# Spreading the expert-weight splitting over more slots of the attention pipeline, with the first expert's load moved behind it

A Trainium2 kernel in raw Bass, reviewed for correctness before it was run.

## The reference

~~~python
import numpy as np
import jax
import jax.numpy as jnp
def _softmax(x, axis=-1):
    return jax.nn.softmax(x, axis=axis)
def _gelu(x):
    return jax.nn.gelu(x, approximate=True)
def _silu(x):
    return jax.nn.silu(x)
def _sigmoid(x):
    return jax.nn.sigmoid(x)
def _layernorm(x, axis=-1, eps=1e-05):
    m = jnp.mean(x, axis=axis, keepdims=True)
    v = jnp.var(x, axis=axis, keepdims=True)
    return (x - m) / jnp.sqrt(v + eps)
def _scatter_add(tgt, idx, src, axis=0):
    return tgt.at[idx].add(src)
def _segment_sum(src, seg, n):
    return jax.ops.segment_sum(src, seg, n)
kernel_name = 'mk_conv_attn_hybrid_d2_conv_nchw1024_r4_29b6e8'
def setup_inputs(seed: int=0):
    np.random.seed(seed)
    _w = jnp.asarray
    def _rec_inputs():
        import jax
        import jax.numpy as jnp
        _gk = jax.random.key(seed)
        x = -0.0003957 + 1 * jax.random.normal(jax.random.fold_in(_gk, 1), (16, 256, 14, 14), jnp.float32)
        return x
    x = _rec_inputs()
    def _L0_conv_setup():
        import jax, jax.numpy as jnp
        import numpy as np
        EPS = 1e-05
        def _conv(x, w, b, stride, pad):
            y = jax.lax.conv_general_dilated(x, w, window_strides=(stride, stride), padding=[(pad, pad), (pad, pad)], dimension_numbers=('NCHW', 'OIHW', 'NCHW'))
            return y + b.reshape(1, -1, 1, 1)
        def _bn(x, gamma, beta):
            mean = jnp.mean(x, axis=(0, 2, 3), keepdims=True)
            var = jnp.var(x, axis=(0, 2, 3), keepdims=True)
            xn = (x - mean) * jax.lax.rsqrt(var + EPS)
            return gamma.reshape(1, -1, 1, 1) * xn + beta.reshape(1, -1, 1, 1)
        key = jax.random.key(seed)
        ks = jax.random.split(key, 8)
        N, Cin, H, W = (16, 256, 14, 14)
        P = 64
        Cout = P * 4
        def kaiming(k, shape):
            fan_in = shape[1] * shape[2] * shape[3]
            return jax.random.normal(k, shape, jnp.float32) * np.float32(np.sqrt(2.0 / fan_in))
        return {'x': jax.random.normal(ks[0], (N, Cin, H, W), jnp.float32), 'w1': kaiming(ks[1], (P, Cin, 1, 1)), 'b1': jnp.zeros((P,), jnp.float32), 'g1': jnp.ones((P,), jnp.float32), 'be1': jnp.zeros((P,), jnp.float32), 'w2': kaiming(ks[2], (P, P, 3, 3)), 'b2': jnp.zeros((P,), jnp.float32), 'g2': jnp.ones((P,), jnp.float32), 'be2': jnp.zeros((P,), jnp.float32), 'w3': kaiming(ks[3], (Cout, P, 1, 1)), 'b3': jnp.zeros((Cout,), jnp.float32), 'g3': jnp.ones((Cout,), jnp.float32), 'be3': jnp.zeros((Cout,), jnp.float32), 'residual_scale': jnp.zeros((1,), jnp.float32)}
    _L0_conv_all = _L0_conv_setup()
    _L0_conv_in = {k: v for k, v in _L0_conv_all.items() if k in ('w1', 'b1', 'g1', 'be1', 'w2', 'b2', 'g2', 'be2', 'w3', 'b3', 'g3', 'be3', 'residual_scale')}
    del _L0_conv_all
    def _L1_attn_setup():
        import jax, jax.numpy as jnp
        import numpy as np
        HEADS = 16
        DIM_HEAD = 16
        SCALE = DIM_HEAD ** (-0.5)
        key = jax.random.key(seed)
        k1, k2, k3 = jax.random.split(key, 3)
        B, N, D = (4, 2048, 256)
        inner = HEADS * DIM_HEAD
        x = jax.random.normal(k1, (B, N, D), dtype=jnp.float32)
        w_qkv = jax.random.normal(k2, (D, 3 * inner), dtype=jnp.float32) * D ** (-0.5)
        w_out = jax.random.normal(k3, (inner, D), dtype=jnp.float32) * inner ** (-0.5)
        b_out = jnp.zeros((D,), dtype=jnp.float32)
        return {'x': x, 'w_qkv': w_qkv, 'w_out': w_out, 'b_out': b_out}
    _L1_attn_all = _L1_attn_setup()
    _L1_attn_in = {k: v for k, v in _L1_attn_all.items() if k in ('w_qkv', 'w_out', 'b_out')}
    del _L1_attn_all
    def _L1_ffn_setup():
        import jax, jax.numpy as jnp
        import numpy as np
        TOP_K = 2
        key = jax.random.key(seed)
        ks = jax.random.split(key, 7)
        E, D, F = (8, 256, 1024)
        B, S = (4, 512)
        s_in = 1.0 / np.sqrt(D)
        s_ff = 1.0 / np.sqrt(F)
        return {'x': jax.random.normal(ks[0], (B, S, D), jnp.float32), 'gate_w': jax.random.normal(ks[1], (D, E), jnp.float32) * s_in, 'gate_b': jax.random.normal(ks[2], (E,), jnp.float32) * 0.01, 'w1': jax.random.normal(ks[3], (E, D, F), jnp.float32) * s_in, 'b1': jax.random.normal(ks[4], (E, F), jnp.float32) * 0.01, 'w2': jax.random.normal(ks[5], (E, F, D), jnp.float32) * s_ff, 'b2': jax.random.normal(ks[6], (E, D), jnp.float32) * 0.01}
    _L1_ffn_all = _L1_ffn_setup()
    _L1_ffn_in = {k: v for k, v in _L1_ffn_all.items() if k in ('gate_w', 'gate_b', 'w1', 'b1', 'w2', 'b2')}
    del _L1_ffn_all
    return {'x': x, 'L0_conv_w1': _L0_conv_in['w1'], 'L0_conv_b1': _L0_conv_in['b1'], 'L0_conv_g1': _L0_conv_in['g1'], 'L0_conv_be1': _L0_conv_in['be1'], 'L0_conv_w2': _L0_conv_in['w2'], 'L0_conv_b2': _L0_conv_in['b2'], 'L0_conv_g2': _L0_conv_in['g2'], 'L0_conv_be2': _L0_conv_in['be2'], 'L0_conv_w3': _L0_conv_in['w3'], 'L0_conv_b3': _L0_conv_in['b3'], 'L0_conv_g3': _L0_conv_in['g3'], 'L0_conv_be3': _L0_conv_in['be3'], 'L0_conv_residual_scale': _L0_conv_in['residual_scale'], 'L1_attn_w_qkv': _L1_attn_in['w_qkv'], 'L1_attn_w_out': _L1_attn_in['w_out'], 'L1_attn_b_out': _L1_attn_in['b_out'], 'L1_ffn_gate_w': _L1_ffn_in['gate_w'], 'L1_ffn_gate_b': _L1_ffn_in['gate_b'], 'L1_ffn_w1': _L1_ffn_in['w1'], 'L1_ffn_b1': _L1_ffn_in['b1'], 'L1_ffn_w2': _L1_ffn_in['w2'], 'L1_ffn_b2': _L1_ffn_in['b2']}
def reference(x, L0_conv_w1, L0_conv_b1, L0_conv_g1, L0_conv_be1, L0_conv_w2, L0_conv_b2, L0_conv_g2, L0_conv_be2, L0_conv_w3, L0_conv_b3, L0_conv_g3, L0_conv_be3, L0_conv_residual_scale, L1_attn_w_qkv, L1_attn_w_out, L1_attn_b_out, L1_ffn_gate_w, L1_ffn_gate_b, L1_ffn_w1, L1_ffn_b1, L1_ffn_w2, L1_ffn_b2):
    import jax
    import jax.numpy as jnp
    def _L0_conv_ref(x, w1, b1, g1, be1, w2, b2, g2, be2, w3, b3, g3, be3, residual_scale):
        import jax, jax.numpy as jnp
        import numpy as np
        EPS = 1e-05
        def _conv(x, w, b, stride, pad):
            y = jax.lax.conv_general_dilated(x, w, window_strides=(stride, stride), padding=[(pad, pad), (pad, pad)], dimension_numbers=('NCHW', 'OIHW', 'NCHW'))
            return y + b.reshape(1, -1, 1, 1)
        def _bn(x, gamma, beta):
            mean = jnp.mean(x, axis=(0, 2, 3), keepdims=True)
            var = jnp.var(x, axis=(0, 2, 3), keepdims=True)
            xn = (x - mean) * jax.lax.rsqrt(var + EPS)
            return gamma.reshape(1, -1, 1, 1) * xn + beta.reshape(1, -1, 1, 1)
        out = jax.nn.relu(_bn(_conv(x, w1, b1, 1, 0), g1, be1))
        out = jax.nn.relu(_bn(_conv(out, w2, b2, 1, 1), g2, be2))
        out = _bn(_conv(out, w3, b3, 1, 0), g3, be3)
        out = jax.nn.softplus(residual_scale)[0] * out
        out = x + out
        return jax.nn.relu(out)
    def _L1_attn_ref(x, w_qkv, w_out, b_out):
        import jax, jax.numpy as jnp
        import numpy as np
        HEADS = 16
        DIM_HEAD = 16
        SCALE = DIM_HEAD ** (-0.5)
        B, N, D = x.shape
        h, d = (HEADS, DIM_HEAD)
        qkv = x @ w_qkv
        q, k, v = jnp.split(qkv, 3, axis=-1)
        def to_heads(t):
            return t.reshape(B, N, h, d).transpose(0, 2, 1, 3).reshape(B * h, N, d)
        q, k, v = map(to_heads, (q, k, v))
        q = jax.nn.softmax(q * SCALE, axis=-1)
        k = jax.nn.softmax(k, axis=-2)
        context = jnp.einsum('bnd,bne->bde', q, k)
        out = jnp.einsum('bde,bnd->bne', context, v)
        out = out.reshape(B, h, N, d).transpose(0, 2, 1, 3).reshape(B, N, h * d)
        return out @ w_out + b_out
    def _L1_ffn_ref(x, gate_w, gate_b, w1, b1, w2, b2):
        import jax, jax.numpy as jnp
        import numpy as np
        TOP_K = 2
        B, S, D = x.shape
        E = gate_b.shape[0]
        flat = x.reshape(-1, D)
        T = flat.shape[0]
        logits = flat @ gate_w + gate_b
        probs = jax.nn.softmax(logits, axis=-1)
        top_p, top_i = jax.lax.top_k(probs, TOP_K)
        top_w = top_p / (jnp.sum(top_p, axis=-1, keepdims=True) + 1e-09)
        rows = jnp.arange(T)[:, None]
        comb = jnp.zeros((T, E), dtype=flat.dtype).at[rows, top_i].add(top_w)
        out = jnp.zeros_like(flat)
        for e in range(E):
            h = jax.nn.gelu(flat @ w1[e] + b1[e], approximate=False)
            y = h @ w2[e] + b2[e]
            out = out + comb[:, e:e + 1] * y
        return out.reshape(B, S, D)
    def _gn(v, G=32, eps=1e-05):
        B_, C_, H_, W_ = v.shape
        g = v.reshape(B_, G, C_ // G, H_, W_)
        m = jnp.mean(g, axis=(2, 3, 4), keepdims=True)
        s = jnp.var(g, axis=(2, 3, 4), keepdims=True)
        return ((g - m) / jnp.sqrt(s + eps)).reshape(v.shape)
    def _ln_c(v, eps=1e-06):
        m = jnp.mean(v, axis=1, keepdims=True)
        s = jnp.var(v, axis=1, keepdims=True)
        return (v - m) / jnp.sqrt(s + eps)
    def _ln_t(v, eps=1e-05):
        m = jnp.mean(v, axis=-1, keepdims=True)
        s = jnp.var(v, axis=-1, keepdims=True)
        return (v - m) / jnp.sqrt(s + eps)
    def _to_tokens(v):
        B_, C_, H_, W_ = v.shape
        return v.reshape(B_, C_, H_ * W_).transpose(0, 2, 1)
    def _from_tokens(t, like):
        B_, C_, H_, W_ = like.shape
        return t.transpose(0, 2, 1).reshape(B_, C_, H_, W_)
    x = _L0_conv_ref(x, L0_conv_w1, L0_conv_b1, L0_conv_g1, L0_conv_be1, L0_conv_w2, L0_conv_b2, L0_conv_g2, L0_conv_be2, L0_conv_w3, L0_conv_b3, L0_conv_g3, L0_conv_be3, L0_conv_residual_scale)
    t = _to_tokens(x)
    t = t + _L1_attn_ref(_ln_t(t), L1_attn_w_qkv, L1_attn_w_out, L1_attn_b_out)
    t = t + _L1_ffn_ref(_ln_t(t), L1_ffn_gate_w, L1_ffn_gate_b, L1_ffn_w1, L1_ffn_b1, L1_ffn_w2, L1_ffn_b2)
    x = _from_tokens(t, x)
    return x
_drawn_inputs = setup_inputs
def setup_inputs(seed=0):
    import zlib
    import numpy as np
    out = dict(_drawn_inputs(seed))
    spreads = {'L0_conv_b1': (0.0, 0.8),
     'L0_conv_g1': (1.0, 0.2),
     'L0_conv_be1': (0.0, 0.1),
     'L0_conv_b2': (0.0, 0.8),
     'L0_conv_g2': (1.0, 0.2),
     'L0_conv_be2': (0.0, 0.1),
     'L0_conv_b3': (0.0, 0.8),
     'L0_conv_g3': (1.0, 0.2),
     'L0_conv_be3': (0.0, 0.1),
     'L1_attn_b_out': (0.0, 0.1)}
    factors = {'L1_ffn_b1': 8.0, 'L1_ffn_b2': 7.712}
    for name, (base, spread) in spreads.items():
        noise = np.random.default_rng([zlib.crc32(name.encode()), seed]).standard_normal(out[name].shape)
        drawn = base * np.exp(spread * noise) if base else spread * noise
        out[name] = jnp.asarray(drawn.astype(out[name].dtype))
    for name, factor in factors.items():
        out[name] = (out[name] * factor).astype(out[name].dtype)
    return out
~~~

## The kernel before

This version passed the check below.

Parts that the change does not touch are left out, as marked.

~~~python
from contextlib import ExitStack
import concourse.bass as bass
from concourse import mybir
F32 = mybir.dt.float32
I32 = mybir.dt.int32
FR = mybir.dt.float32r
U32 = mybir.dt.uint32
ALU = mybir.AluOpType
ACT = mybir.ActivationFunctionType
X = mybir.AxisListType.X
B, C, HW, SIDE = 16, 256, 196, 14
TOKENS = B * HW
MID = 64
HALF = HW // 2
TILES = B * 2
CHUNKS = 8
CW = 2 * HW
HEADS, DH = 16, 16
E, FF = 8, 1024
BN_EPS = LN_EPS = 1e-5
COLS = -(-TOKENS // 128)
NONE = E * COLS
ROW = C + E
SLOTS = (2 * TOKENS - E) // 128 + E
W1HI, W1LO, W2HI, W2LO = 0, 2 * FF, 4 * FF, 6 * FF
WSET = 8 * FF
BSET = FF + C
UNITS = 2 * E
UW = 2 * FF
EARLY = 2
LAG = {"in": 0, "norm": 1, "qkv": 2, "soft": 3, "ctx": 4, "out": 5, "norm2": 6}
STEPS = {
    "in": {"vec": ["mix0", "mix1"], "act": ["relu0", "relu1", "keep"], "pe": ["turn"]},
    "norm": {"vec": ["stat0", "stat1", "agg0", "agg1"], "act": ["norm0", "norm1", "xT"], "pe": ["xT"], "pool": ["bias"]},
    "qkv": {"pe": ["v", "q", "k"]},
    "soft": {"vec": ["kmax", "kneg", "qmax", "qsub", "qsum", "qrec", "krec"],
             "act": ["v", "kexp0", "kexp1", "qexp", "kT"], "pe": ["kT"], "pool": ["q"]},
    "ctx": {"vec": ["ctx0", "ctx1"], "act": ["proj"], "pe": ["ctx", "proj"]},
    "out": {"vec": ["add"], "pe": ["out"]},
    "norm2": {"vec": ["stat0", "stat1", "agg0", "agg1"], "act": ["norm0", "norm1", "xT"], "pe": ["xT", "logits"]},
    "root": {"vec": ["eps", "seed", "guess"] + [f"newton{k}{m}" for k in range(3) for m in range(3)] + ["shift"]},
    "route": {"vec": ["bias", "max", "sub", "sum", "rec", "prob", "top0", "top1", "top2", "top3",
                      "at0", "at1", "at2", "at3", "den", "atf", "denr", "one1", "one2", "both", "run0", "comb",
                      "run1", "scale", "run2", "run3", "pos", "pos1", "pos2", "slot1", "slot2", "slots",
                      "column", "row", "places"],
              "act": ["exp"], "pe": ["rank"]},
}
ROUTE_LAG = 8
SLOTS_A = B + 9
HOT_LAG = 11
POOL_HALVES = 14
RING = 6
def after(stage, engine, name, i):
    steps = STEPS[stage][engine]
    return i * len(steps) + steps.index(name) + 1
def moe_block(nc, x, w1t, w2t, w3t, norms, res_scale, wqkv, wout, bout, gate_w, gate_b, ew1, ew2, eb, out):
    split_w = nc.dram_tensor("split_weights", [E, 128, 2, 2 * UW], F32, kind="Internal").ap()
    norm_rows = nc.dram_tensor("normalised_rows", [TOKENS + 128, ROW], F32, kind="Internal").ap()
    ctx = ExitStack()
    with ctx:
        def sb(name, shape, dt=F32):
            return ctx.enter_context(nc.sbuf_tensor(name, shape, dt))
        def sem(name):
            return ctx.enter_context(nc.semaphore(name))
        img = sb("img", [128, B, 4 * HW])
        vecs = sb("vecs", [128, 3, 3, 2])
        bst = sb("bst", [128, 2, CHUNKS, 6])
        bmv = sb("bmv", [128, 2, 2])
        bn = sb("bn", [128, 8, 2])
        rs = sb("rs", [128, 6])
        coef = sb("coef", [128, 3, 2, 2])
        wq = sb("wq", [128, 2, 3 * C])
        wo = sb("wo", [128, 2, C])
        bo2 = sb("bo2", [HALF, 2, C])
        gw = sb("gw", [128, 2, E])
        gb = sb("gb", [HALF, 4, E])
        ident = sb("ident", [128, 128])
        ones = sb("ones", [HALF, 128])
        upper = sb("upper", [HALF, HALF])
        heads = sb("heads", [128, 128])
        iotf = sb("iotf", [128, NONE])
        expert_id = sb("expert_id", [HALF, 4, E])
        expert_row = sb("expert_row", [HALF, 4, E])
        tokid_i = sb("tokid_i", [HALF, TILES], I32)
        tokid = sb("tokid", [HALF, TILES])
        xT = sb("xT", [128, 2, 2, HW])
        stt = sb("stt", [HALF, 2, 2, 2, 6])
        mv = sb("mv", [HALF, 2, 2, 2, 2])
        sm = sb("sm", [HALF, 2, 4, 2, 2])
        qr = sb("qr", [HALF, 2, 3, 2 * HEADS])
        kx = sb("kx", [128, 2, 4, 2])
        lg = sb("lg", [HALF, 2, 4, E])
        rt = sb("rt", [HALF, 12, 4, E])
        rv = sb("rv", [HALF, 2, 8, 4])
# ... lines 95 to 126 left out
        with ExitStack() as scope:
            def mem(name, shape, dt=F32):
                return scope.enter_context(nc.sbuf_tensor(name, shape, dt))
# ... lines 130 to 139 left out
            padrow = scope.enter_context(nc.sbuf_tensor("padrow", [128, ROW], F32))
        with ExitStack() as scope:
            def mem(name, shape):
                return scope.enter_context(nc.sbuf_tensor(name, shape, F32))
# ... lines 144 to 162 left out
        ps = ctx.enter_context(nc.psum_tensor("ps", [128, 8, 512], F32))
# ... lines 164 to 181 left out
        S = {st: {en: sem(f"{st}_steps_of_{en}") for en in STEPS[st]} for st in STEPS}
# ... lines 183 to 239 left out
                if between:
                    between()
        @block.sync
        def _(sp):
            for q in range(4):
                for k in range(2):
                    sp.dma_start(img[:, 4 * q:4 * q + 4, k * HW:(k + 1) * HW],
                                 x[4 * q:4 * q + 4, k * 128:(k + 1) * 128, :].rearrange("b p n -> p b n")
                                 ).then_inc(s_x[q], 16)
            sp.dma_start(vecs[:, :, :, :], norms).then_inc(s_wc, 16)
            for h in range(2):
                part = slice(h * MID, (h + 1) * MID)
                sp.dma_start(w2s[part, :, :], w2t.rearrange("y x i o -> i (y x) o")).then_inc(s_wc, 16)
                sp.dma_start(w3s[part, :], w3t).then_inc(s_wc, 16)
            sp.dma_start(rs[:, 0:1], res_scale.rearrange("(a b) -> a b", a=1).to_broadcast([128, 1])).then_inc(s_wc, 16)
            def rest_made(u):
                if u < EARLY:
                    sp.wait_ge(s_lo, u + 1)
                else:
                    sp.wait_ge(s_lo_vec, u - EARLY + 1)
            def load_matrix(u):
                if u >= 2:
                    rest_made(u - 2)
                src = ew1[u // 2] if u % 2 == 0 else ew2[u // 2]
                sp.dma_start(raw[u % 2].rearrange("p (k f) -> p k f", k=2 if u % 2 == 0 else 8),
                             src.rearrange("(k p) f -> p k f", p=128)).then_inc(s_raw[u % 2], 16)
            def store_parts(u):
                sp.wait_ge(s_hi, u + 1)
                rest_made(u)
                sp.dma_start(split_w[u // 2, :, u % 2, :],
                             wset[:, (u % 2) * 3 * UW + UW:(u % 2 + 1) * 3 * UW].bitcast(F32)).then_inc(s_split[u % 2], 16)
            load_matrix(0)
            load_matrix(1)
            sp.dma_start(wq[:, :, :], wqkv.rearrange("(k p) n -> p k n", p=128)).then_inc(s_wa, 16)
            sp.dma_start(wo[:, :, :], wout.rearrange("(k p) n -> p k n", p=128)).then_inc(s_wa, 16)
            sp.dma_start(gw[:, :, :], gate_w.rearrange("(k p) n -> p k n", p=128)).then_inc(s_wa, 16)
            for j in range(2):
                sp.dma_start(bo2[:, j, :], bout.rearrange("(a n) -> a n", a=1).to_broadcast([HALF, C])).then_inc(s_wa, 16)
            for j in range(4):
                sp.dma_start(gb[:, j, :], gate_b.rearrange("(a n) -> a n", a=1).to_broadcast([HALF, E])).then_inc(s_wa, 16)
            def load_part(e, n):
                p, w = e % 2, WSET // WPARTS
                if n or e:
                    sp.wait_ge(s_w, LOAD_E * e + 16 * n)
                if n < WPARTS:
                    sp.dma_start(wset[:, p * WSET + n * w:p * WSET + (n + 1) * w].bitcast(F32),
                                 split_w[e].rearrange("p m n -> p (m n)")[:, n * w:(n + 1) * w]).then_inc(s_w, 16)
                else:
                    sp.dma_start(bset[:, p * BSET:(p + 1) * BSET],
                                 eb[e:e + 1, :].to_broadcast([128, BSET])).then_inc(s_w, 16)
            def load_expert(e):
                for n in range(WPARTS + 1):
                    load_part(e, n)
            sp.wait_ge(s_const, NCONST)
            sp.dma_start(norm_rows[TOKENS:TOKENS + 128, :], padrow[:, :]).then_inc(s_padw, 16)
            sp.dma_start(out[TOKENS:TOKENS + 128, :], padrow[:, 0:C]).then_inc(s_padw, 16)
            def split_step(u):
                store_parts(u)
                if u + 2 < UNITS:
                    load_matrix(u + 2)
            for u in range(EARLY):
                split_step(u)
            for n in range(SLOTS_A):
                if n + EARLY < UNITS:
                    split_step(n + EARLY)
                i = n - LAG["out"]
                if 0 <= i < B:
                    wait_for(sp, "out", "vec", "add", i)
                    sp.dma_start(out[i * HW:(i + 1) * HW, :].rearrange("(j p) d -> p j d", p=HALF),
                                 img[0:HALF, i, 0:2 * C].rearrange("p (j d) -> p j d", j=2)).then_inc(s_res, 16)
                if n > ROUTE_LAG and n % 2:
                    g = (n - ROUTE_LAG) // 2
                    wait_for(sp, "route", "vec", "scale", g)
                    wait_for(sp, "norm2", "act", "norm1", 2 * g + 1)
                    at = (2 * g) % RING
                    sp.dma_start(norm_rows[2 * g * HW:(2 * g + 2) * HW, :].rearrange("(j p) d -> p j d", p=HALF),
                                 rows[:, at:at + 2, :, :].rearrange("p i j d -> p (i j) d")
                                 ).then_inc(s_rows[g % (RING // 2)], 16)
                if n == UNITS - EARLY:
                    for a in range(2):
                        sp.wait_ge(s_split[a], 16 * UNITS // 2)
                if UNITS - EARLY <= n <= UNITS - EARLY + WPARTS:
                    load_part(0, n - UNITS + EARLY)
            load_expert(1)
            sp.wait_ge(s_tab, TAB_STEPS)
            ends = [sp.value_load(last_tile[0:1, e - 2:e - 1], min_val=1, max_val=SLOTS) for e in range(2, E)]
            for e in range(2, E):
                sp.wait_ge(s_y1, ends[e - 2])
                load_expert(e)
        @block.gpsimd
        def _(pool):
            count = [0]
            def built(ins):
                ins.then_inc(s_const, 1)
                count[0] += 1
                pool.wait_ge(s_const, count[0])
            built(pool.memset(pad[:, :].bitcast(F32), 0.0))
            for t, v in ((ident, 0.0), (ones, 1.0), (upper, 1.0), (heads, 1.0), (padrow, 0.0)):
                built(pool.memset(t[:, :], v))
            built(pool.memset(run[:, :, :, :], 0.0))
            built(pool.memset(lt[:, :, :], 1.0))
            built(pool.iota(tokid_i[:, :], pattern=[[HALF, TILES]], base=1, channel_multiplier=1))
            built(pool.iota(iot, pattern=[[1, NONE]], base=0, channel_multiplier=0))
            built(pool.affine_select(out=ident[:, :], in_=ident[:, :], compare_op=ALU.not_equal, fill=1.0,
                                     base=0, pattern=[[-1, 128]], channel_multiplier=1))
            built(pool.affine_select(out=upper[:, :], in_=upper[:, :], compare_op=ALU.is_gt, fill=0.0,
                                     base=0, pattern=[[1, HALF]], channel_multiplier=-1))
            hv = heads[:, :].rearrange("p (h d) -> p h d", d=DH)
            built(pool.affine_select(out=hv, in_=hv, compare_op=ALU.is_ge, fill=0.0,
                                     base=0, pattern=[[-DH, 8], [0, DH]], channel_multiplier=1))
            built(pool.affine_select(out=hv, in_=hv, compare_op=ALU.is_ge, fill=0.0,
                                     base=DH - 1, pattern=[[DH, 8], [0, DH]], channel_multiplier=-1))
            built(pool.affine_select(out=lt[:, :, :], in_=lt[:, :, :], compare_op=ALU.is_ge, fill=0.0,
                                     base=0, pattern=[[1, E], [-1, E]], channel_multiplier=0))
            built(pool.iota(cnti[:, :], pattern=[[0, E]], base=TOKENS + 1, channel_multiplier=1))
            built(pool.tensor_copy(spare[:, :], cnti[:, 0:1]))
            built(pool.tensor_copy(tokid[:, :], tokid_i[:, :]))
            built(pool.tensor_copy(iotf[:, :], iot))
            built(pool.memset(table[:, :], 0.0))
            for j in range(4):
                built(pool.tensor_copy(expert_id[:, j, :], iot[0:HALF, 0:E]))
            for j in range(4):
                built(pool.tensor_scalar(expert_row[:, j, :], expert_id[:, j, :], float(128 * COLS), None, ALU.mult))
            assert count[0] == NCONST
            def split_rest(u):
                a = u % 2
                pool.wait_ge(s_hi, u + 1)
                pool.tensor_tensor(part_lo[a], raw[a], part_hi[a].bitcast(F32), ALU.subtract).then_inc(s_lo, 1)
            pool.wait_ge(s_wh, 2)
            pool.tensor_tensor(w2c[:, :, 1, :], w2s[:, :, :], w2c[:, :, 0, :].bitcast(F32),
                               ALU.subtract).then_inc(s_wl, 1)
            pool.tensor_tensor(w3l[:, :], w3s[:, :], w3h[:, :].bitcast(F32), ALU.subtract).then_inc(s_wl, 1)
            pool.wait_ge(s_pl, CHUNKS)
            for u in range(EARLY):
                split_rest(u)
            def norm_bias(i):
                wait_for(pool, "norm", "act", "norm1", i)
                t = img[0:HALF, i, 0:2 * C]
                pool.tensor_tensor(t, t, bo2[:, :, :].rearrange("p j d -> p (j d)"), ALU.add).then_inc(S["norm"]["pool"], 1)
            def soft_q(i):
                p = i % 2
                wait_for(pool, "soft", "vec", "qrec", i)
                wait_for(pool, "ctx", "pe", "ctx", i - 2)
                pool.tensor_tensor(qn[:, p, :].rearrange("p (g d) -> p g d", d=DH),
                                   qe[:, p, :].rearrange("p (g d) -> p g d", d=DH),
                                   qr[:, p, 2, :].unsqueeze(2).to_broadcast([HALF, 2 * HEADS, DH]),
                                   ALU.mult).then_inc(S["soft"]["pool"], 1)
            pool.wait_ge(s_wa, 9 * 16)
            for n in range(SLOTS_A):
                if 0 <= n - HOT_LAG < POOL_HALVES:
                    hot_cols(pool, n - HOT_LAG)
# ... lines 391 to 429 left out
        def _(act):
            def split_leading(u):
                a = u % 2
                act.wait_ge(s_raw[a], 16 * (u // 2 + 1))
# ... lines 434 to 442 left out
            for u in range(2):
                split_leading(u)
            def apply(layer, c):
                if layer or c >= 2:
# ... lines 447 to 471 left out
                p = i % 2
                for k in range(2):
                    wait_for(act, "in", "vec", f"mix{k}", i)
                    act.activation(tc[:, p, k, :], tc[:, p, k, :], ACT.Relu,
                                   bias=coef[:, 2, 1, k:k + 1]).then_inc(S["in"]["act"], 1)
            def in_keep(i):
                wait_for(act, "in", "pe", "turn", i)
                act.copy(img[0:HALF, i, 0:2 * C], psT[0:HALF, :]).then_inc(S["in"]["act"], 1)
            def normalise(stage, which, i, n, out):
                act.wait_ge(S["root"]["vec"], n * len(STEPS["root"]["vec"]))
                for j in range(2):
                    act.activation(out[j], img[0:HALF, i, j * C:(j + 1) * C], ACT.Identity,
                                   scale=sm[:, n % 2, 1, which, j:j + 1],
                                   bias=sm[:, n % 2, 3, which, j:j + 1]).then_inc(S[stage]["act"], 1)
            def norm_norm(i, n):
                wait_for(act, "norm", "pe", "xT", i - 2)
                normalise("norm", 0, i, n, [xh[:, i % 2, j, :] for j in range(2)])
            def norm2_norm(i, n):
                if i >= RING:
                    g = (i - RING) // 2
                    act.wait_ge(s_rows[g % (RING // 2)], 16 * (g // (RING // 2) + 1))
                normalise("norm2", 1, i, n, [rows[:, i % RING, j, 0:C] for j in range(2)])
            def norm_xT(i):
                wait_for(act, "norm", "pe", "xT", i)
                wait_for(act, "qkv", "pe", "k", i - 2)
                act.copy(xT[:, i % 2, :, :].rearrange("p k n -> p (k n)"), psX[:, 0:CW]).then_inc(S["norm"]["act"], 1)
            def soft_v(i):
                wait_for(act, "qkv", "pe", "v", i)
                wait_for(act, "out", "pe", "out", i - 3)
                act.copy(vT[:, i % 3, :, :].rearrange("p k n -> p (k n)"), psV[:, 0:CW]).then_inc(S["soft"]["act"], 1)
            def soft_exps(i):
                p = i % 2
                wait_for(act, "soft", "vec", "kneg", i)
                wait_for(act, "soft", "pe", "kT", i - 2)
                for h in range(2):
                    act.activation(ek[:, p, h, :], psK[:, h * HW:(h + 1) * HW], ACT.Exp, bias=kx[:, p, 1, h:h + 1],
                                   accum_out=kx[:, p, 2, h:h + 1]).then_inc(S["soft"]["act"], 1)
                wait_for(act, "soft", "vec", "qsub", i)
                act.activation(qe[:, p, :], qe[:, p, :], ACT.Exp, scale=float(DH) ** -0.5).then_inc(S["soft"]["act"], 1)
            def soft_kT(i):
                p = i % 2
                wait_for(act, "soft", "pe", "kT", i)
                wait_for(act, "ctx", "pe", "ctx", i - 2)
                act.copy(ekt[:, p, :, :].rearrange("p j d -> p (j d)"), psE[0:HALF, :]).then_inc(S["soft"]["act"], 1)
            def ctx_proj(i):
                wait_for(act, "ctx", "pe", "proj", i)
                wait_for(act, "out", "pe", "out", i - 2)
                act.copy(pr[:, i % 2, :, :].rearrange("p k d -> p (k d)"), psE[:, :]).then_inc(S["ctx"]["act"], 1)
            def norm2_xT(i):
                wait_for(act, "norm2", "pe", "xT", i)
                wait_for(act, "norm2", "pe", "logits", i - 2)
                act.copy(xT2[:, i % 2, :, :].rearrange("p k n -> p (k n)"), psL[:, 0:CW]).then_inc(S["norm2"]["act"], 1)
            def route_exp(g):
                wait_for(act, "route", "vec", "sub", g)
                act.activation(rt[:, 0], rt[:, 0], ACT.Exp).then_inc(S["route"]["act"], 1)
            for n in range(SLOTS_A):
                for stage, do in (("soft", soft_v), ("soft", soft_exps), ("in", in_relu),
                                  ("soft", soft_kT), ("norm2", lambda i: norm2_norm(i, n)),
                                  ("norm", lambda i: norm_norm(i, n)), ("in", in_keep), ("ctx", ctx_proj)):
                    if 0 <= n - LAG[stage] < B:
                        do(n - LAG[stage])
                if n >= ROUTE_LAG and n % 2 == 0 and (n - ROUTE_LAG) // 2 < B // 2:
                    route_exp((n - ROUTE_LAG) // 2)
                if n + EARLY < UNITS:
                    split_leading(n + EARLY)
                for stage, do in (("norm", norm_xT), ("norm2", norm2_xT)):
                    if 0 <= n - LAG[stage] < B:
                        do(n - LAG[stage])
            act.activation(rs[:, 2:3], rs[:, 1:2], ACT.Gelu)
            act.wait_ge(s_tab, TAB_STEPS)
            def pick_ids(i, r):
                column = act.value_load(tbi[0:1, 1, bass.ds(i, 1)], min_val=0, max_val=NONE)
                act.copy(ids[:, r % 4, :], table_ids[:, bass.ds(column, 1)]).then_inc(s_ids, 1)
            def keep_ids(i, r):
                act.wait_ge(s_ids, i + 1)
                if not isinstance(i, int) or i >= 2:
                    act.wait_ge(s_add, 16 * i - 16)
                act.copy(ids_add[:, r % 2, :], ids[:, r % 4, :]).then_inc(s_kept, 1)
            def turned(i, p):
                act.wait_ge(s_eT, i + 1)
                act.copy(xrTh[:, p, :], ps[:, 0, 0:C]).then_inc(s_xhi, 1)
            def gelu(i, p):
                for h in range(2):
                    act.wait_ge(s_hb, 2 * i + h + 1)
                    act.activation(hb[:, p, h * 512:(h + 1) * 512], hb[:, p, h * 512:(h + 1) * 512],
                                   ACT.Gelu).then_inc(s_ge, 1)
            def turned_hidden(i, p):
                for h in range(2):
                    act.wait_ge(s_hT, 2 * i + h + 1)
                    act.copy(hTh[:, p, h * 512:(h + 1) * 512], ps[:, 3 + h, :]).then_inc(s_hhi, 1)
            def act_slot(m, r):
                st = isinstance(m, int)
                p = r % 2
                if not st or 0 <= m - 2 < SLOTS:
                    turned_hidden(m - 2, p)
                if not st or m < SLOTS:
                    turned(m, p)
                if not st or m + 2 < SLOTS:
                    if not st or m >= 2:
                        act.wait_ge(s_kept, m - 1)
                    pick_ids(m + 2, r + 2)
                if not st or 0 <= m - 1 < SLOTS:
                    gelu(m - 1, 1 - p)
                    keep_ids(m - 1, r + 3)
            pick_ids(0, 0)
            pick_ids(1, 1)
            for m in range(4):
                act_slot(m, m)
            with act.Fori(0, SLOTS // 8 - 1) as g:
                for r in range(8):
                    act_slot(8 * g + 4 + r, r)
            for m in range(SLOTS - 4, SLOTS + 2):
                act_slot(m, m % 4)
        @block.tensor
        def _(pe):
            pe.wait_ge(s_w1, 32)
            for c in range(CHUNKS):
                if c % 2 == 0:
                    pe.wait_ge(s_x[c // 2], 32)
                for k in range(2):
                    last = pe.matmul(ps_chunk(c), w1s[:, k, :], img[:, 2 * c:2 * c + 2, k * HW:(k + 1) * HW],
                                     start=(k == 0), stop=(k == 1))
                last.then_inc(s_conv, 1)
            pv = pad[:, :].rearrange("p (b r c) -> p b r c", b=B, c=16)
            pe.wait_ge(s_wl, 2)
            for c in range(CHUNKS):
                pe.wait_ge(s_pl, c + 1)
                for t in range(9):
# ... lines 600 to 714 left out
            def table_half(q):
# ... lines 716 to 722 left out
                last.then_inc(s_tmm, 1)
            for n in range(SLOTS_A + 3):
                if n > HOT_LAG:
                    table_half(n - HOT_LAG - 1)
                if n == SLOTS_A - 1:
                    wait_for(pe, "route", "vec", "run3", B // 2 - 1)
                    pe.matmul(psX[:, 0:E], ones[:, :], run[:, (B // 2) % 2, 0, :], start=True, stop=True).then_inc(s_cntp, 1)
                for stage, do in (("out", out_out), ("qkv", lambda i: qkv_kv(i, psV, 2 * C, "v"))):
                    if 0 <= n - LAG[stage] < B:
                        do(n - LAG[stage])
                if n >= ROUTE_LAG + 2 and n % 2 == 0 and n < SLOTS_A:
                    route_rank((n - ROUTE_LAG - 2) // 2)
                for stage, lag, do in (("norm2", 1, norm2_logits), ("soft", 0, soft_kT), ("ctx", 0, ctx_ctx), ("qkv", 0, qkv_q),
# ... lines 736 to 808 left out
        def _(dve):
            V, I = nc.vector, s_sp
# ... lines 811 to 818 left out
            def coefficients(m, parts, halves, mult=None):
                P, H = slice(0, parts), slice(0, halves)
# ... lines 821 to 856 left out
            V.scalar_tensor_tensor(out=rs[:, 1:2], in0=rs[:, 0:1], scalar=-1.0, in1=rs[:, 0:1], op0=ALU.mult,
                                   op1=ALU.max).then_inc(s_sp, 1)
            dve.wait_ge(s_sp, 2)
            V.tensor_scalar(rs[:, 3:4], rs[:, 2:3], 1.0, None, ALU.add).then_inc(s_sp, 1)
# ... lines 861 to 878 left out
            dve.wait_ge(s_sp, 4)
            V.scalar_tensor_tensor(out=rs[:, 5:6], in0=rs[:, 0:1], scalar=0.0, in1=rs[:, 4:5], op0=ALU.max,
                                   op1=ALU.add).then_inc(s_sp, 1)
            dve.wait_ge(s_sp, 5)
# ... lines 883 to 937 left out
            def soft_maxes(i):
                p = i % 2
                wait_for(dve, "qkv", "pe", "k", i)
                V.tensor_reduce(kx[:, p, 0, :], psK[:, 0:CW].rearrange("p (h n) -> p h n", h=2), X,
                                ALU.max).then_inc(S["soft"]["vec"], 1)
                fill()
                wait_for(dve, "soft", "vec", "kmax", i)
                V.tensor_scalar(kx[:, p, 1, :], kx[:, p, 0, :], -1.0, None, ALU.mult).then_inc(S["soft"]["vec"], 1)
                fill()
                q = psQ[0:HALF, :].rearrange("p (g d) -> p g d", d=DH)
                V.tensor_reduce(qr[:, p, 0, :], q, X, ALU.max).then_inc(S["soft"]["vec"], 1)
                fill()
                wait_for(dve, "soft", "vec", "qmax", i)
# ... lines 951 to 973 left out
            def out_add(i):
                wait_for(dve, "out", "pe", "out", i)
                wait_for(dve, "norm", "pool", "bias", i)
                V.tensor_tensor(img[0:HALF, i, 0:2 * C], psC[0:HALF, :], img[0:HALF, i, 0:2 * C],
                                ALU.add).then_inc(S["out"]["vec"], 1)
            def split_rest(u):
                a = u % 2
                dve.wait_ge(s_hi, u + 1)
# ... lines 982 to 993 left out
            def route_choose(g):
# ... lines 995 to 999 left out
                yield
                sig = step("max", g, "bias")
                V.tensor_reduce(v[:, 0, :], L, X, ALU.max).then_inc(*sig)
                yield
                sig = step("sub", g, "max")
                V.tensor_tensor(L, L, over(v[:, 0, :]), ALU.subtract).then_inc(*sig)
            def route_top(g):
# ... lines 1007 to 1017 left out
                for t in range(4):
                    sig = step(f"top{t}", g, "prob" if t == 0 else None)
                    V.max(top[:, t, :], L[:, t, :]).then_inc(*sig)
                yield
                for t in range(4):
# ... lines 1023 to 1095 left out
            def tile_table():
# ... lines 1097 to 1102 left out
                dve.wait_ge(s_tab, tab[0])
                link(V.tensor_scalar(ntl[:, 0, :], cnti[:, :], 1.0, None, ALU.max))
                yield
                dve.wait_ge(s_tab, tab[0])
# ... lines 1107 to 1128 left out
                link(V.tensor_tensor(tb[:, 3, :], iotf[:, 0:64], tb[:, 2, :], ALU.subtract))
                yield
                dve.wait_ge(s_tab, tab[0])
                link(V.scalar_tensor_tensor(out=tb[:, 3, :], in0=tb[:, 1, :], scalar=float(COLS), in1=tb[:, 3, :],
                                            op0=ALU.mult, op1=ALU.add))
                yield
                dve.wait_ge(s_tab, tab[0])
                link(V.tensor_scalar(tbi[:, 1, :], tb[:, 3, :], float(NONE), None, ALU.min))
                yield
                dve.wait_ge(s_tab, tab[0])
                link(V.tensor_scalar(tb[:, 4, :], tb[:, 1, :], float(E - 1), None, ALU.min))
                yield
                dve.wait_ge(s_tab, tab[0])
                link(V.tensor_copy(tbi[:, 0, :], tb[:, 4, :]))
                yield
                dve.wait_ge(s_tab, tab[0])
                link(V.tensor_copy(tb[:, 0, 2:SLOTS + 2], tb[:, 4, 0:SLOTS]))
                yield
                dve.wait_ge(s_tab, tab[0])
                t5 = tb[:, 0, 0:SLOTS + 4].rearrange("p (g t) -> p g t", t=4)
                N4 = SLOTS // 4
                link(V.tensor_copy(packed[:, 0, 1:N4], t5[:, 1:N4, 0]))
                yield
                dve.wait_ge(s_tab, tab[0])
                for n in range(1, 6):
                    src = t5[:, 1:N4, n] if n < 4 else t5[:, 2:N4 + 1, n - 4]
                    link(V.scalar_tensor_tensor(out=packed[:, n % 2, 1:N4], in0=src, scalar=float(8 ** n),
                                                in1=packed[:, (n + 1) % 2, 1:N4], op0=ALU.mult, op1=ALU.add))
                    yield
                    dve.wait_ge(s_tab, tab[0])
                link(V.tensor_copy(packedi[:, 1:N4], packed[:, 1, 1:N4]))
                yield
                dve.wait_ge(s_tab, tab[0])
                link(V.tensor_tensor(is_expert, tb[:, 4, :].unsqueeze(2).to_broadcast([128, 64, E]),
                                     iotf[:, 0:E].unsqueeze(1).to_broadcast([128, 64, E]), ALU.is_equal))
                yield
                dve.wait_ge(s_tab, tab[0])
            for n in range(SLOTS_A):
                i = {stage: n - LAG[stage] for stage in LAG}
                on = {stage: 0 <= i[stage] < B for stage in LAG}
                g = (n - ROUTE_LAG) // 2
                pair = 0 <= g < B // 2
                if n % 2 == 1 and pair:
                    chains[1] = route_top(g)
                if on["norm"]:
                    wait_for(dve, "in", "act", "keep", i["norm"])
                    stats("norm", 0, i["norm"], n)
                if on["norm2"]:
                    wait_for(dve, "out", "vec", "add", i["norm2"])
                    stats("norm2", 1, i["norm2"], n)
                if on["norm"] or on["norm2"]:
                    chains[0] = inverse_roots(n, 0 if on["norm"] else 1, 2 if on["norm2"] else 1)
                    fill()
                if on["soft"]:
                    soft_maxes(i["soft"])
                if n > HOT_LAG:
                    add_table(n - HOT_LAG - 1)
                    fill()
                if on["out"]:
                    out_add(i["out"])
                    fill()
                if on["in"]:
                    in_mix(i["in"])
                if EARLY <= n - 1 + EARLY < UNITS:
                    split_rest(n - 1 + EARLY)
                if n % 2 == 0 and g >= 1:
                    chains[1] = route_slots(g - 1)
                for _ in chains[0]:
                    next(chains[1], None)
                if on["ctx"]:
                    ctx_ctx(i["ctx"])
                    fill()
                if n % 2 == 0 and pair:
                    for _ in chains[1]:
                        pass
                    chains[1] = route_choose(g)
                    fill()
                if on["soft"]:
                    soft_sums(i["soft"])
                if n == SLOTS_A - 1:
                    chains[0] = tile_table()
                for _ in chains[1]:
                    next(chains[0], None)
                if 0 <= n - HOT_LAG < B:
                    hot_rows(dve, n - HOT_LAG, fill)
                    if n - HOT_LAG >= POOL_HALVES:
                        hot_cols(dve, n - HOT_LAG, fill)
            for q in range(SLOTS_A - HOT_LAG - 1, B):
                if q > SLOTS_A - HOT_LAG - 1:
                    hot_rows(dve, q, fill)
                    hot_cols(dve, q, fill)
                add_table(q)
            for _ in chains[0]:
                pass
            dve.wait_ge(s_tadd, B)
            link(V.tensor_scalar(table_pad[:, :], table[:, :], 0.0, spare[:, 0:1], ALU.is_equal, ALU.mult))
            dve.wait_ge(s_tab, tab[0])
            link(V.scalar_tensor_tensor(out=table_ids[:, :], in0=table_pad[:, :], scalar=-1.0, in1=table[:, :],
                                        op0=ALU.add, op1=ALU.add))
            assert tab[0] == TAB_STEPS, tab[0]
            def turned_hidden(i, p):
                for h in range(2):
                    dve.wait_ge(s_hhi, 2 * i + h + 1)
                    part = slice(h * 512, (h + 1) * 512)
                    V.tensor_tensor(hTl[:, p, part], ps[:, 3 + h, :], hTh[:, p, part].bitcast(F32),
                                    ALU.subtract).then_inc(s_hlo, 1)
            def turned(i, p, e):
                dve.wait_ge(s_w, e * LOAD_E + LOAD_E)
                dve.wait_ge(s_xhi, i + 1)
                V.tensor_tensor(xrTl[:, p, :], ps[:, 0, 0:C], xrTh[:, p, :].bitcast(F32), ALU.subtract).then_inc(s_xlo, 1)
            def expert_of(i):
                return dve.value_load(tbi[0:1, 0, bass.ds(i, 1)], min_val=0, max_val=E - 1)
            def experts_of(g):
                six = dve.value_load(packedi[0:1, bass.ds(g, 1)], min_val=0, max_val=8 ** 6 - 1)
                return [(six >> (3 * n)) & (E - 1) for n in range(6)]
            def bias_hidden(i, p, e):
                off = (e & 1) * BSET
                for h in range(2):
                    dve.wait_ge(s_h, 2 * i + h + 1)
                    V.tensor_tensor(hb[:, p, h * 512:(h + 1) * 512], ps[:, 1 + h, :],
                                    bset[:, bass.ds(off + h * 512, 512)], ALU.add).then_inc(s_hb, 1)
            def finish(i, p, e):
                off = (e & 1) * BSET
                dve.wait_ge(s_yp, i + 1)
                V.tensor_tensor(yb[:, p, :], ps[:, 5, 0:C], bset[:, bass.ds(off + FF, C)], ALU.add).then_inc(s_y1, 1)
                if not isinstance(i, int) or i >= 2:
                    dve.wait_ge(s_add, i * 16 - 16)
                dve.wait_ge(s_y1, i + 1)
# ... lines 1257 to 1297 left out
NCONST = 28
WPARTS = 4
LOAD_E = 16 * (WPARTS + 1)
NCW = 6
MAGIC = 0x5F3759DF + 1
TAB_STEPS = 26
_NAMES = ["x", "w1t", "w2t", "w3t", "norms", "res_scale", "wqkv", "wout", "bout", "gate_w", "gate_b", "ew1", "ew2", "eb"]
def kernel(x, L0_conv_w1, L0_conv_b1, L0_conv_g1, L0_conv_be1, L0_conv_w2, L0_conv_b2, L0_conv_g2, L0_conv_be2,
# ... lines 1306 to 1329 left out
    for name, value in zip(_NAMES, values):
        a = np.ascontiguousarray(value)
        arrays[f"in_{name}"] = a
        args.append(nc.dram_tensor(f"in_{name}", a.shape, mybir.dt.from_np(a.dtype), kind="ExternalInput").ap())
    args.append(nc.dram_tensor("out_0", (TOKENS + 128, C), F32, kind="ExternalOutput").ap())
# ... lines 1335 to 1339 left out
~~~

## The change

The expert weights are split into leading and remaining parts, unit by unit, alongside the attention pipeline. Until now one unit went into each of the first fourteen slots. The new table `SPLIT_AT` names the slot of each unit, so that the crowded middle slots get a unit only every second slot and the lighter late slots take the rest. The load of expert 0's split weights into `wset` then starts after `LAST_SPLIT`, one part per slot, with any parts still left issued after the loop.

~~~diff
--- before.py
+++ after.py
@@ -27,8 +27,10 @@
 BSET = FF + C
 UNITS = 2 * E
 UW = 2 * FF
 EARLY = 2
+SPLIT_AT = dict(zip((0, 1, 2, 3, 4, 5, 7, 9, 11, 13, 15, 16, 17, 18), range(EARLY, UNITS)))
+LAST_SPLIT = max(SPLIT_AT)
 LAG = {"in": 0, "norm": 1, "qkv": 2, "soft": 3, "ctx": 4, "out": 5, "norm2": 6}
 STEPS = {
     "in": {"vec": ["mix0", "mix1"], "act": ["relu0", "relu1", "keep"], "pe": ["turn"]},
     "norm": {"vec": ["stat0", "stat1", "agg0", "agg1"], "act": ["norm0", "norm1", "xT"], "pe": ["xT"], "pool": ["bias"]},
@@ -299,10 +301,10 @@
                     load_matrix(u + 2)
             for u in range(EARLY):
                 split_step(u)
             for n in range(SLOTS_A):
-                if n + EARLY < UNITS:
-                    split_step(n + EARLY)
+                if n in SPLIT_AT:
+                    split_step(SPLIT_AT[n])
                 i = n - LAG["out"]
                 if 0 <= i < B:
                     wait_for(sp, "out", "vec", "add", i)
                     sp.dma_start(out[i * HW:(i + 1) * HW, :].rearrange("(j p) d -> p j d", p=HALF),
@@ -314,13 +316,15 @@
                     at = (2 * g) % RING
                     sp.dma_start(norm_rows[2 * g * HW:(2 * g + 2) * HW, :].rearrange("(j p) d -> p j d", p=HALF),
                                  rows[:, at:at + 2, :, :].rearrange("p i j d -> p (i j) d")
                                  ).then_inc(s_rows[g % (RING // 2)], 16)
-                if n == UNITS - EARLY:
+                if n == LAST_SPLIT + 1:
                     for a in range(2):
                         sp.wait_ge(s_split[a], 16 * UNITS // 2)
-                if UNITS - EARLY <= n <= UNITS - EARLY + WPARTS:
-                    load_part(0, n - UNITS + EARLY)
+                if n > LAST_SPLIT:
+                    load_part(0, n - LAST_SPLIT - 1)
+            for n in range(SLOTS_A - LAST_SPLIT - 1, WPARTS + 1):
+                load_part(0, n)
             load_expert(1)
             sp.wait_ge(s_tab, TAB_STEPS)
             ends = [sp.value_load(last_tile[0:1, e - 2:e - 1], min_val=1, max_val=SLOTS) for e in range(2, E)]
             for e in range(2, E):
@@ -531,10 +535,10 @@
                     if 0 <= n - LAG[stage] < B:
                         do(n - LAG[stage])
                 if n >= ROUTE_LAG and n % 2 == 0 and (n - ROUTE_LAG) // 2 < B // 2:
                     route_exp((n - ROUTE_LAG) // 2)
-                if n + EARLY < UNITS:
-                    split_leading(n + EARLY)
+                if n in SPLIT_AT:
+                    split_leading(SPLIT_AT[n])
                 for stage, do in (("norm", norm_xT), ("norm2", norm2_xT)):
                     if 0 <= n - LAG[stage] < B:
                         do(n - LAG[stage])
             act.activation(rs[:, 2:3], rs[:, 1:2], ACT.Gelu)
@@ -1188,10 +1192,10 @@
                     out_add(i["out"])
                     fill()
                 if on["in"]:
                     in_mix(i["in"])
-                if EARLY <= n - 1 + EARLY < UNITS:
-                    split_rest(n - 1 + EARLY)
+                if n - 1 in SPLIT_AT:
+                    split_rest(SPLIT_AT[n - 1])
                 if n % 2 == 0 and g >= 1:
                     chains[1] = route_slots(g - 1)
                 for _ in chains[0]:
                     next(chains[1], None)
~~~

## The check

The check is the build for the chip, then a run in the instruction-level simulator with its race detector on. The run must end, and the outputs must be finite and agree with the reference within bounds. The ways it can end:

A. it passes
B. a data race: two accesses to the same memory (SBUF, PSUM or DRAM) that nothing orders, a PSUM bank conflict among them
C. a semaphore race: a wait that different increments can meet, or an increment or clear that is not ordered with a wait and can change what the wait sees
D. deadlock or hang: instructions wait on each other for ever, whether the build finds the cycle, the simulator stops, or the run times out
E. NaN or inf turns up in an output or on the way
F. wrong values: finite, but they differ from the reference by more than the check allows
G. a read of memory that was never written or still holds another tile's data, or an access out of bounds
H. the build refuses the kernel: no space, an operand or instruction that the hardware rules do not allow, or a check of the builder such as low-precision accumulation
I. the chip stops the program with an error

## The review, before the run

**Table.** `SPLIT_AT` has fourteen keys (0–5, 7, 9, 11, 13, 15–18), matched with units 2 to 15, so every unit appears once. `LAST_SPLIT` is 18. Sync and Scalar use `n in SPLIT_AT`. Vector uses `n - 1 in SPLIT_AT`, so its last unit falls at n = 19, below `SLOTS_A` = 25. Unit order is unchanged, so the counts on `s_hi`, `s_lo_vec`, `s_raw` and `s_split` still match their waits.

**Deadlock.** At slot n, `store_parts` waits for Vector's slot n + 1, as before.
- Scalar's `split_leading(15)` at n = 18 needs `load_matrix(15)`. Sync issues that at n = 16, after Vector's slot 17.
- `norm2_norm` at n = 20 needs row store 4, which Sync issues at n = 17 after Vector's slot 18.
- Row store 3 at n = 15 waits for `scale` 3, which Vector makes in slot 15.

No wait points forward into its own waiter.

**Split area against expert 0's load.** The work area is `wset[0:12288]`, and expert 0 occupies `wset[0:8192]`. At n = 19 Sync waits for `16 * UNITS // 2` = 128 on each `s_split`, which is eight stores each. Every store followed `s_hi` and `rest_made`, so all readers of `raw` are finished. This is safe. The table work from n = 11 already ran beside the splits in the old version, so the later splits show no new overlap there.

**Expert 0's parts: the least trusted place.** The old condition had an upper bound, `n <= UNITS - EARLY + WPARTS`. The new one is only `if n > LAST_SPLIT: load_part(0, n - LAST_SPLIT - 1)`.

The loop runs to n = 24. Slots 19 to 24 therefore call `load_part(0, 0)` to `load_part(0, 5)`, which is six calls. Valid parts are 0 to 4: four weight parts and the bias row. The trailing `range(SLOTS_A - LAST_SPLIT - 1, WPARTS + 1)` is `range(6, 5)`, which is empty and corrects nothing.

`load_part(0, 5)` does not fail on an index. It waits for `s_w >= 80`, takes the `else` branch, loads expert 0's biases into `bset` a second time and adds 16 to `s_w`. Expert 0 now contributes 96, while `LOAD_E` is 80.

**Consequences on `s_w`.** Each load was meant to wait for every earlier one, so that only one was in flight on this semaphore.
- `load_part(1, 0)` waits for `s_w >= 80`, already true, and goes out beside the surplus bias load.
- `load_part(1, 1)` then waits for 96. Either of the two loads in flight can supply those 16, and their completions may also mix. The Trainium skill's page "DMA: Bandwidth & Descriptors" says that completion is not FIFO per issuing engine, and that two DMAs sharing a semaphore can satisfy a wait before the intended one has landed.
- Every later `s_w` wait is 16 short in the same way.

**Data consequences.** Vector's `turned` waits for 80 before expert 0. Nothing orders the surplus write of `bset[:, 0:BSET]` against the reads in `bias_hidden`. For expert 1 the wait for 160 can be met by the surplus load plus four weight parts, before that expert's biases land. These are data races, but their reads come only after the tile table, the gather and the first expert matmuls. Sync's ambiguous wait for 96 comes right after slot 24, well before them.

The surplus load writes the same values, and the waits use `>=`, so no hang follows. Wrong numbers would need late timing on a bias load.

**Other classes.** Arithmetic, shapes and dtypes are unchanged, and the surplus DMA has legal bounds. Neither a build refusal nor a NaN is indicated.

Chances: A 3%, B 27%, C 62%, D 2%, E 1%, F 3%, G 1%, H 0.5%, I 0.5%.

Forecast: C

## The result

The version failed with a semaphore race.

~~~text
SemaphoreRace: SP (I-228) waits for semaphore $163 expert_weights_loaded >= 96, which can be met by SP (I-224) (incremented it to 96) and also by SP (I-226) (incremented it to 112): on hardware the wait may pass after either.
~~~

## The repair

A later version passed the same check. Against the failing version:

~~~diff
--- before.py
+++ after.py
@@ -314,22 +314,20 @@
                     wait_for(sp, "route", "vec", "scale", g)
                     wait_for(sp, "norm2", "act", "norm1", 2 * g + 1)
                     at = (2 * g) % RING
                     sp.dma_start(norm_rows[2 * g * HW:(2 * g + 2) * HW, :].rearrange("(j p) d -> p j d", p=HALF),
                                  rows[:, at:at + 2, :, :].rearrange("p i j d -> p (i j) d")
                                  ).then_inc(s_rows[g % (RING // 2)], 16)
                 if n == LAST_SPLIT + 1:
                     for a in range(2):
                         sp.wait_ge(s_split[a], 16 * UNITS // 2)
-                if n > LAST_SPLIT:
+                if LAST_SPLIT < n <= LAST_SPLIT + 1 + WPARTS:
                     load_part(0, n - LAST_SPLIT - 1)
-            for n in range(SLOTS_A - LAST_SPLIT - 1, WPARTS + 1):
-                load_part(0, n)
             load_expert(1)
             sp.wait_ge(s_tab, TAB_STEPS)
             ends = [sp.value_load(last_tile[0:1, e - 2:e - 1], min_val=1, max_val=SLOTS) for e in range(2, E)]
             for e in range(2, E):
                 sp.wait_ge(s_y1, ends[e - 2])
                 load_expert(e)
         @block.gpsimd
         def _(pool):
             count = [0]
~~~

## Why

**The fault.** It lies in the call that feeds expert 0's load into the Sync loop:

`if n > LAST_SPLIT: load_part(0, n - LAST_SPLIT - 1)`

`LAST_SPLIT` is 18 and `SLOTS_A` is `B + 9` = 25, so the condition holds for n = 19 to 24. That makes six calls, with second arguments 0 to 5. An expert has five parts: `WPARTS` = 4 weight parts and one bias row. The earlier condition, `UNITS - EARLY <= n <= UNITS - EARLY + WPARTS`, covered n = 14 to 18 and made exactly five calls.

The line after the loop, `for n in range(SLOTS_A - LAST_SPLIT - 1, WPARTS + 1)`, is `range(6, 5)` and runs no trip. It handles a loop that ends too early for five parts, not one that runs too long.

**What the sixth call does.** `load_part` tests only `if n < WPARTS`. Argument 5 goes to the `else` branch, which loads expert 0's row of `eb` into `bset` again and adds 16 to `s_w`.

**The arithmetic on `s_w`.**
- The first five loads bring it to 80 = `LOAD_E`. Each of them after the first waits for all those before it.
- At n = 24, `load_part(0, 5)` waits for 80 and issues the surplus load, which brings the count to 96.
- `load_expert(1)` follows at once. `load_part(1, 0)` waits for `LOAD_E * 1 + 0` = 80. That is already met, so its load goes out while the surplus load may still be in flight. It brings the count to 112.
- `load_part(1, 1)` waits for `LOAD_E * 1 + 16` = 96. Two unordered loads can supply those 16.

These are the values in the message: a Sync wait for 96 on `expert_weights_loaded`, one increment to 96 and one to 112. They identify I-224 as the surplus load, I-226 as expert 1's first part and I-228 as the wait of its second part.

**The repair.** The deciding line is `if LAST_SPLIT < n <= LAST_SPLIT + 1 + WPARTS:`. It admits n = 19 to 23, so parts 0 to 4 are loaded once each. Expert 0 contributes 80 again. `load_part(1, 0)` then waits for a full drain, and every later wait on `s_w` in `load_part` has only one load that can meet it. This cures the fault: the extra load is gone, and no wait was loosened to satisfy the checker.

Deleting the trailing loop changes nothing at these sizes, because it was already empty. The deletion is safe because slot 23 is still inside the 25-slot loop.

The repair leaves `SPLIT_AT` and its uses on Sync, Scalar and Vector as they were, and the repaired version passed. The new slot schedule was therefore not the cause.

**Not settled.** The message reports this wait alone. Whether later `s_w` waits, or the accesses to `bset` and `wset`, would also have been reported, and whether that run's outputs would have been right, is not shown.

## On a chip

It could do harm, though this was not run on a chip. The skill page "DMA: Bandwidth & Descriptors" says that two DMAs in flight on one semaphore can satisfy a wait before the earlier one has landed; by the code's arithmetic, expert 1's last weight part and its bias row can then be in flight together, and Vector's wait for 160 in `turned` could pass with either one still missing. Sync's early pass at 96 only issues the next load sooner, and the surplus load rewrites the same bias values, so wrong results would depend on timing.

## The review in hindsight

The review was right, and the deciding step was to count the calls: "Slots 19 to 24 therefore call `load_part(0, 0)` to `load_part(0, 5)`, which is six calls." It then followed the extra 16 to `load_part(1, 1)` and named the same wait for 96 that the tool reported. It put C above B by ordering the two in time: the ambiguous wait comes right after slot 24, and the reads of `bset` only after the tile table and the first matmuls.

One statement is too narrow: "Wrong numbers would need late timing on a bias load." With the count 16 too high, `load_part(1, 4)` waits for 144, which is reached once parts 0 to 2 of expert 1 have landed. The bias load then runs beside weight part 3, and the wait for 160 can be met by the bias while that weight part is still missing. The remark that every later `s_w` wait is 16 short already implied this.

## What to carry to other kernels

When a chunked load moves to another place in a loop, count the calls at both ends of the range with real numbers; a clean-up loop for a short range does nothing for a long one. A helper whose `else` branch takes any index past the last part turns an extra call into an extra DMA with an extra increment, not an index error. On a semaphore with cumulative `>=` waits, one surplus increment makes every later wait whose threshold does not count it short by that amount, and can leave two loads in flight either of which can satisfy it.
